# A change to a kernel

A Trainium2 kernel in raw Bass. Each change is traced through the code before it is run; then its result is given, and at the end why.

## The inputs

The reference program's inputs, by name, type and shape:

~~~text
L0_attn_hidden_states: float32 [4, 512, 512]
L0_attn_q_weight: float32 [512, 512]
L0_attn_q_scale: float32 [512]
L0_attn_k_weight: float32 [128, 512]
L0_attn_k_scale: float32 [128]
L0_attn_v_weight: float32 [128, 512]
L0_attn_v_scale: float32 [128]
L0_attn_o_weight: float32 [512, 512]
L0_attn_o_scale: float32 [512]
L0_ffn_w1: float32 [1792, 512]
L0_ffn_mean_w1: float32 [1792, 512]
L0_ffn_w2: float32 [512, 1792]
L0_ffn_mean_w2: float32 [512, 1792]
L0_ffn_w3: float32 [1792, 512]
L0_ffn_mean_w3: float32 [1792, 512]
~~~

## The kernel

This version passes the check below. Parts that the changes do not touch are left out, as marked.

~~~python
import numpy as np
import concourse.bass as bass
from concourse import mybir
from contextlib import ExitStack
FP32 = mybir.dt.float32
FP32R = mybir.dt.float32r
BF16 = mybir.dt.bfloat16
I32 = mybir.dt.int32
I8 = mybir.dt.int8
ALU = mybir.AluOpType
ACT = mybir.ActivationFunctionType
AX = mybir.AxisListType
P = 128
BATCH, SEQ, HID = 4, 512, 512
HEADS, KV_HEADS = 32, 8
HEAD_DIM = HID // HEADS
REP = HEADS // KV_HEADS
GROUPS = BATCH * KV_HEADS
INTER = 1792
KT = HID // P
TT = SEQ // P
NT = BATCH * TT
IT = INTER // P
QT, KTILE, VTILE, OT = 0, 4, 5, 6
WTILES = 10
BIT_IN = 768
EPS = 1e-5
FLT_MAX = float(np.finfo(np.float32).max)
GUARD = 1e6
SHIFT_MAX = 3e38
ROWS = 3 * HEAD_DIM
# ... lines 32 to 34 left out
RING3 = (4, 5, 7)
ITEMS = (KTILE, QT, VTILE, QT + 1, QT + 2, QT + 3)
# ... lines 37 to 50 stand in the diff
Q_RING = 3
V_SLOTS = 3
def positive(eng, sem, value):
    if not isinstance(value, int) or value > 0:
        eng.wait_ge(sem, value)
def settle(eng):
    eng.nop(nofuse=True)
Y_RING = 2
RING = 4
class Chain:
    def __init__(self, eng, sem):
        self.eng, self.sem, self.base, self.k, self.saved = eng, sem, 0, 0, 0
    def link(self, ins):
        ins.then_inc(self.sem, 1)
        self.k += 1
        self.eng.wait_ge(self.sem, self.base + self.k)
# ... lines 67 to 72 left out
def decoder_layer(nc, x, q_w, q_s, k_w, k_s, v_w, v_s, o_w, o_s, w1, m1, w2, m2, w3, m3, out):
    ctx = ExitStack()
    def sem(name):
        return ctx.enter_context(nc.semaphore(name))
    def sems(name, n):
        return [sem(f"{name}{i}") for i in range(n)]
# ... lines 79 to 86 left out
    ident = keep("ident", [P, P])
# ... lines 88 to 91 left out
    fac_row = keep("fac_row", [P, 2, KT, P])
# ... lines 93 to 103 left out
    k_slot = [mid(f"k_slot{s}", [P, SEQ], FP32R) for s in range(4)]
# ... lines 105 to 110 left out
        w_nat = sb("w_nat", [P, WTILES, HID])
        w_sgn = sb("w_sgn", [P, WTILES, HID], BF16)
    probs = [mid(f"probs{s}", [P, REP, SEQ]) for s in range(TT)]
    mid("below_late", [P, 1280])
    with ExitStack() as scope:
        sb = region(scope)
        xn = sb("xn", [P, TT, HID])
        signs = sb("signs_qkv", [P, KT, BIT_IN], FP32R)
        scl = sb("scl", [P, WTILES])
        wstat = sb("wstat", [P, 6, WTILES])
# ... lines 121 to 126 left out
        q_hi = [sb(f"q_hi{s}", [P, SEQ], FP32R) for s in range(Q_RING)]
        q_lo = [sb(f"q_lo{s}", [P, SEQ], FP32R) for s in range(Q_RING)]
        g_mask = [sb(f"g_mask{p}", [P, SEQ], I32) for p in range(2)]
        g_alt = [sb(f"g_alt{p}", [P, SEQ]) for p in range(2)]
# ... lines 131 to 141 left out
    an = late("an", [P, TT, HID])
    ah = late("ah", [P, KT, SEQ], FP32R)
    al = late("al", [P, KT, SEQ], FP32R)
    x1 = late("x1", [P, TT, HID])
    oy = late("oy", [P, SEQ])
    o_mask = late("o_mask", [P, SEQ], I32)
    o_alt = late("o_alt", [P, SEQ])
    st2 = late("st2", [P, TT, 6])
# ... lines 150 to 156 left out
    with ExitStack() as scope:
        sb = region(scope)
        gate = sb("gate", [P, SEQ])
        hh = [sb(f"hh{p}", [P, SEQ], FP32R) for p in range(2)]
        hl = [sb(f"hl{p}", [P, SEQ], FP32R) for p in range(2)]
        res = sb("res", [P, TT, HID])
    psum = ctx.enter_context(nc.psum_tensor("psum", [P, 8, 512], FP32))
    BANK = [psum[:, i, :] for i in range(8)]
    x_in = sems("x_in", BATCH)
# ... lines 166 to 171 stand in the diff
    sgnT_ok = sem("sgnT_ok")
    signs_ok = sem("signs_ok")
    fac_mm = sem("fac_mm")
    fac_ok = sem("fac_ok")
# ... lines 176 to 178 left out
    xn_ok = sem("xn_ok")
    xT_ok = sem("xT_ok")
    xe_ok = sem("xe_ok")
    xh_ok = sem("xh_ok")
    xl_ok = sem("xl_ok")
    q0_mm = sem("q0_mm")
    q_mm = sem("q_mm")
    y0_ok = sem("y0_ok")
    yq_ok = sem("yq_ok")
    mask_ok = sem("mask_ok")
    yg_ok = sem("yg_ok")
    qh_ok = sem("qh_ok")
    ql_ok = sem("ql_ok")
    part_out = sems("part_out", Q_RING)
    vT_mm = sem("vT_mm")
    v_ok = sem("v_ok")
    slot_in = sems("slot_in", 4)
    slot_init = sem("slot_init")
    first_in = sem("first_in")
# ... lines 198 to 215 left out
    an_in = sem("an_in")
    x_again = sem("x_again")
    rec_ok = sem("rec_ok")
    aT_ok = sem("aT_ok")
    ah_ok = sem("ah_ok")
# ... lines 221 to 226 stand in the diff
    ve2_ok = sem("ve2_ok")
    rstd2_ok = sem("rstd2_ok")
# ... lines 229 to 251 left out
    res_ok = sem("res_ok")
    out_done = sem("out_done")
# ... lines 254 to 262 stand in the diff
    NORM_STEP = KT + TT
    LAG = 4
    MT = KTILE + 2
# ... lines 266 to 275 left out
    STORES = 3 * 16
# ... lines 277 to 280 left out
    def first_heads(eng, part, jj, done):
        src = (q_hi, q_hi, q_lo)[part][1]
        for h in range(2):
            r = HALF * h + HEAD_DIM * part
            eng.dma_start(q_slot[0][r:r + HEAD_DIM, jj, :].bitcast(FP32),
                          src[HEAD_DIM * (2 * h + jj):HEAD_DIM * (2 * h + jj + 1)].bitcast(FP32)).then_inc(done, 16)
    def first_keys(eng, part):
# ... lines 288 to 294 stand in the diff
                          q_dram[g, 2 * h:2 * h + 2].rearrange("j r t -> r j t")).then_inc(done, 16)
            eng.dma_start(k_slot[s][HALF * h:HALF * h + ROWS].bitcast(FP32), k_dram[g]).then_inc(done, 16)
    def beside(g, kt):
# ... lines 298 to 303 stand in the diff
            if 0 <= at - ITEM_AT[i] < 2:
                return "item", b, i, at - ITEM_AT[i]
        if at == VT_AT:
# ... lines 307 to 310 left out
        for kt in range(TT):
# ... lines 312 to 342 left out
    def _(sp):
        def load_tokens(b, t0, tiles):
            sp.dma_start(xn[:, t0:t0 + tiles, :], x[b].rearrange("(t p) c -> p t c", p=P)[:, t0:t0 + tiles, :]
                         ).then_inc(x_in[b], 16)
        def store_item(b, i):
            c = 5 * b + i
            m = ITEMS[STORED[i]]
            hi, lo = q_hi[c % Q_RING][:].bitcast(FP32), q_lo[c % Q_RING][:].bitcast(FP32)
            g = KV_HEADS * b + 2 * m
            def place(r):
                if i == 0:
                    return k_dram[KV_HEADS * b:KV_HEADS * (b + 1), r:r + HEAD_DIM, :]
                return q_dram[g:g + 2, :, r:r + HEAD_DIM, :].rearrange("g j d t -> (g j) d t")
            sp.wait_ge(qh_ok, c + 1)
            sp.dma_start(place((0, HEAD_DIM)[i == 0]), hi).then_inc(part_out[c % Q_RING], 16)
            sp.dma_start(place((HEAD_DIM, 2 * HEAD_DIM)[i == 0]), hi).then_inc(part_out[c % Q_RING], 16)
            sp.wait_ge(ql_ok, c + 1)
            sp.dma_start(place((2 * HEAD_DIM, 0)[i == 0]), lo).then_inc(part_out[c % Q_RING], 16)
        def group_stored(g):
# ... lines 362 to 387 stand in the diff
        def load_shift(g, s):
            for part, ready in enumerate((sh_hi, sh_lo)):
                r = ROWS + part
                sp.wait_ge(ready, g + 1)
                sp.dma_start(q_slot[s][r:P:HALF].bitcast(FP32).rearrange("h j (t c) -> h (j t) c", c=P),
                             shift[s % 2][:, part, :].bitcast(FP32)).then_inc(shift_in[s], 16)
        def store_values(g, s):
            sp.wait_ge(u_ok, g + 1)
            sp.dma_start(u_dram.rearrange("b k r c t -> (b k r c) t")[bass.ds(P * g, P)], u_sb[s % 2][:]
                         ).then_inc(u_out[s % 2], 16)
# ... lines 398 to 405 stand in the diff
            sp.dma_start(dst[:, 2, :].rearrange("p (t c) -> p t c", c=P),
                         sources[2][:, bass.ds(e * P, P)].rearrange("(t p) c -> p t c", p=P)).then_inc(done, 16)
        def load_sums(b):
            settle(sp)
            for k in range(KT):
                sp.dma_start(sums[2 * REP * TT * k:2 * REP * TT * (k + 1)],
                             u_dram[bass.ds(b, 1), k, :, HEAD_DIM, :].rearrange("o r (q t) -> (o r) q t", q=TT)
# ... lines 413 to 446 left out
        def sp_group(g):
            b, at = divmod(4 * g, SLICES)
# ... lines 449 to 451 left out
            if g + 3 < GROUPS:
                positive(sp, t_mm, 16 * g)
                group_stored(g + 3)
# ... lines 455 to 468 stand in the diff
                load_difference(0, 1)
            elif g % 2 == 1 and g // 2 + 1 < IT:
                load_difference(g // 2 + 1, 0)
            elif g % 2 == 0 and g // 2 < IT:
                load_difference(g // 2, 1)
            if b == BATCH - 2 and at == SLICES - 12:
# ... lines 475 to 543 left out
    def _(pool):
        nc.gpsimd.memset(ident[:], 0.0).then_inc(const_ok, 1)
        pool.wait_ge(const_ok, 1)
        nc.gpsimd.affine_select(out=ident[:], in_=ident[:], compare_op=ALU.not_equal, fill=1.0, base=0,
                                pattern=[[-1, P]], channel_multiplier=1).then_inc(const_ok, 1)
        pool.wait_ge(const_ok, 2)
        nc.gpsimd.tensor_copy(ident16[:], ident[:]).then_inc(const_ok, 1)
# ... lines 551 to 556 stand in the diff
            nc.gpsimd.tensor_tensor(rstd[:, c], ve[:, c], half[:, c], ALU.pow).then_inc(rstd_ok, 1)
        token_factor(0)
        pool.wait_ge(rstd_ok, 1)
        for s in range(4):
            for h in range(2):
                nc.gpsimd.memset(k_slot[s][HALF * h + 32:HALF * h + HALF].bitcast(FP32), 1.0).then_inc(slot_init, 1)
        pool.wait_ge(slot_init, 8)
        for s in range(V_SLOTS):
            nc.gpsimd.memset(v_slot[s][:, :, HEAD_DIM:], 1.0).then_inc(slot_init, 1)
        def fill_values(g):
            nc.gpsimd.tensor_copy(v_slot[g % V_SLOTS][:, :, 0:HEAD_DIM], v_sb[:, g, :, :]).then_inc(vs_ok, 1)
        def norm_tokens(b, t):
            n = TT * b + t
            if t == 0:
                token_factor(b)
                pool.wait_ge(rstd_ok, b + 1)
# ... lines 573 to 588 stand in the diff
                pool.wait_ge(q_mm, NI * b)
            raw = xn[:, :, kt * P:(kt + 1) * P]
            hi, lo = [part[:, kt, :].rearrange("p (t c) -> p t c", c=P) for part in (xh, xl)]
            nc.gpsimd.tensor_copy(hi, raw).then_inc(xh_ok, 1)
            pool.wait_ge(xh_ok, 4 * b + kt + 1)
            nc.gpsimd.tensor_tensor(lo, raw, hi.bitcast(FP32), ALU.subtract).then_inc(xl_ok, 1)
        def guard_item(b, i):
            n, m = NI * b + i, ITEMS[i]
            y, alt, mask = yq[n % 2][:], g_alt[n % 2][:], g_mask[n % 2][:]
            pool.wait_ge(yq_ok, n + 1)
            if i == VALUES + 2:
                pool.wait_ge(vT_mm, b + 1)
            else:
                pool.wait_ge(ql_ok, 5 * b + (-1, 0, 1, 2, None, 3)[i])
            nc.gpsimd.tensor_scalar(alt, y, GUARD, -GUARD, ALU.min, ALU.max).then_inc(mask_ok, 1)
            nc.gpsimd.tensor_scalar(mask, y, wstat[:, 4, m:m + 1], 0.0, ALU.mult, ALU.is_equal).then_inc(mask_ok, 1)
        def split_item(b, i):
            c, n = 5 * b + STORED.index(i), NI * b + i
# ... lines 607 to 622 stand in the diff
                    pool.wait_ge(v_ok, (g + 2) // KV_HEADS + 1)
                fill_values(g + 2)
# ... lines 625 to 637 stand in the diff
        for g in range(GROUPS):
            for kt in range(TT):
# ... lines 640 to 661 left out
    def _(act):
        act.nop(nofuse=True).then_inc(silu_ok, CREDIT)
        def load_weight(src, t0, tiles, done):
# ... lines 665 to 674 stand in the diff
            n = SIGN_ORDER.index(m)
            act.wait_ge(sgnT_ok, n + 1)
            dst = signs[:, :, m * P:(m + 1) * P] if m < OT else signs_o[:, :, (m - OT) * P:(m - OT + 1) * P]
            src = BANK[SIGN_BANK[n % 2]].bitcast(BF16)[:, 0:HID].rearrange("p (t c) -> p t c", c=P)
            nc.scalar.activation(dst, src, ACT.Copy).then_inc(signs_ok, 1)
        def scale_item(b, i, bank, half=None):
            n = NI * b + i
            c = slice(0, SEQ) if half is None else slice(HSEQ * half, HSEQ * (half + 1))
            if half == 0:
                act.wait_ge(q0_mm, NI * (b - 1) + i + 1)
            else:
                act.wait_ge(q_mm, n + 1)
            positive(act, yg_ok, n + 1 - Y_RING)
# ... lines 688 to 742 stand in the diff
            if kind == "xT":
                kt = which[0]
                act.wait_ge(xT_ok, 4 * b + kt + 1)
                nc.scalar.activation(xn[:, :, kt * P:(kt + 1) * P], BANK[bank].rearrange("p (t c) -> p t c", c=P),
                                     ACT.Copy).then_inc(xe_ok, 1)
            elif kind == "item":
                scale_item(b, which[0], bank, which[1])
# ... lines 750 to 759 left out
        def act_slice(g, kt):
# ... lines 761 to 773 left out
            for e in range(IT):
# ... lines 775 to 778 left out
                if 3 <= k < 6:
                    nc.scalar.activation(mn[e % 2][:, k - 3, :], wn[e % 2][:, k - 3, :], ACT.Abs,
                                         accum_out=dsum[:, k - 3, e:e + 1]).then_inc(facc_ok, 1)
# ... lines 782 to 835 left out
    def _(dve):
        dve.nop(nofuse=True).then_inc(h_ok, CREDIT)
        dve.nop(nofuse=True).then_inc(hl_ok, CREDIT)
        dve.nop(nofuse=True).then_inc(res_ok, CREDIT)
# ... lines 840 to 846 stand in the diff
            dve.wait_ge(stat_ch, 9 * b + TT)
            for t in range(TT * b, TT * (b + 1)):
                v.bn_aggr(mv[:, t, :], stats[:, t, :]).then_inc(stat_ch, 1)
            dve.wait_ge(stat_ch, 9 * b + 2 * TT)
            c = slice(TT * b, TT * (b + 1))
            v.tensor_scalar(ve[:, c], mv[:, c, 1], EPS, None, ALU.add).then_inc(stat_ch, 1)
# ... lines 853 to 860 stand in the diff
            chain.link(v.tensor_tensor(wstat[:, 5, c], wstat[:, 1, c], scl[:, c], ALU.mult))
            chain.link(v.tensor_scalar(wstat[:, 0, c], wstat[:, 5, c], 0.0, 0.0, ALU.mult, ALU.is_equal))
            v.tensor_scalar(wstat[:, 4, c], wstat[:, 0, c], -1.0, 1.0, ALU.mult, ALU.add)
            v.tensor_scalar(wstat[:, 3, c], wstat[:, 5, c], -FLT_MAX, FLT_MAX, ALU.max, ALU.min).then_inc(oscale_ok, 1)
        for t in range(TT):
            token_stats(0, t)
        token_means(0)
        weight_scales(0)
        dve.wait_ge(rstd_ok, 1)
        for t in range(TT):
            v.tensor_scalar(xn[:, t, :], xn[:, t, :], mv[:, t, 0:1], rstd[:, t:t + 1], ALU.subtract, ALU.mult).then_inc(xn_ok, 1)
        weight_scales(1)
        dve.wait_ge(scl_in, 64)
        output_scales(slice(0, OT))
        dve.wait_ge(oscale_ok, 1)
        def select_item(b, i):
            n = NI * b + i
            dve.wait_ge(mask_ok, 2 * n + 2)
            settle(dve)
            v.copy_predicated(g_alt[n % 2][:], g_mask[n % 2][:], yq[n % 2][:]).then_inc(yg_ok, 1)
# ... lines 881 to 890 stand in the diff
        def lo_item(i):
            c = STORED.index(i)
            dve.wait_ge(qh_ok, c + 1)
            v.tensor_tensor(q_lo[c % Q_RING][:], g_alt[i % 2][:], q_hi[c % Q_RING][:].bitcast(FP32), ALU.subtract).then_inc(ql_ok, 1)
        for kt in range(KT):
            dve.wait_ge(xh_ok, kt + 1)
            v.tensor_tensor(xl[:, kt, :], BANK[kt], xh[:, kt, :].bitcast(FP32), ALU.subtract).then_inc(xl_ok, 1)
        guard(0)
# ... lines 899 to 907 stand in the diff
            pair = psum[:, 2 * jj:2 * jj + 2, :]
            column = nmx[g % 2][:].rearrange("p (h j t) -> p h j t", h=2, j=2)[:, :, jj, q]
            v.tensor_reduce(column, pair, AX.X, ALU.max, negate=True).then_inc(s_max, 1)
        def split_shift(g):
# ... lines 912 to 914 left out
            src = BANK[ring_bank(("max", g))][0:REP * TT, 0:P]
# ... lines 916 to 922 left out
        def attended(b, kt):
            if kt == 0:
                dve.wait_ge(an_in, 128 * (b + 1))
            v.tensor_tensor(an[:, kt, :], an[:, kt, :], al[:, kt, :].bitcast(FP32), ALU.mult).then_inc(aT_ok, 1)
        def lo_attended(b, kt):
            dve.wait_ge(ah_ok, 4 * b + kt + 1)
            v.tensor_tensor(al[:, kt, :], an[:, kt, :], ah[:, kt, :].bitcast(FP32), ALU.subtract).then_inc(al_ok, 1)
        def lo_norm(b, kt):
            dve.wait_ge(fxh_ok, 4 * b + kt + 1)
            v.tensor_tensor(fxl[:, kt, :], BANK[norm_bank(b, kt)], fxh[:, kt, :].bitcast(FP32), ALU.subtract
# ... lines 933 to 940 stand in the diff
        def guard_output(chain):
            y = oy[:]
            chain.link(v.tensor_tensor(o_alt[:], y, y, ALU.is_equal))
            chain.link(v.scalar_tensor_tensor(o_alt[:], o_alt[:], GUARD, y, ALU.mult, ALU.min))
            v.tensor_scalar(o_alt[:], o_alt[:], -GUARD, None, ALU.max)
            chain.link(v.scalar_tensor_tensor(o_mask[:], y, 0.0, row[1], ALU.mult, ALU.is_equal))
        def add_output(b, t, chain):
            settle(dve)
            chain.link(v.copy_predicated(o_alt[:], o_mask[:], oy[:]))
            if t == 0:
                dve.wait_ge(x_again, 32 * (b + 1))
# ... lines 952 to 957 stand in the diff
            add_output(b, t, chain)
        def second_norm(b, chain):
            settle(dve)
            for t in range(TT):
                last = v.bn_aggr(mv2[:, t, :], st2[:, t, :])
            chain.link(last)
            v.tensor_scalar(ve2[:], mv2[:, :, 1], EPS, None, ALU.add).then_inc(ve2_ok, 1)
# ... lines 965 to 970 left out
        c_chain = Chain(dve, c_ch)
        def weight_totals():
            dve.wait_ge(facc_ok, 3 * IT)
            v.tensor_reduce(dtot[:], dsum[:], AX.X, ALU.add).then_inc(dtot_ok, 1)
        def weight_means():
            dve.wait_ge(ctot_mm, 1)
            v.tensor_scalar(coeff[:], BANK[MEAN_BANK][:, 0:3], 1.0 / (INTER * HID), None, ALU.mult).then_inc(coeff_ok, 1)
        def dve_slice(g, kt):
            b, at = g // KV_HEADS, 4 * (g % KV_HEADS) + kt
# ... lines 980 to 1031 stand in the diff
        for e in range(IT):
            slot = e % RING
            dve.wait_ge(m_in[slot], 48 * (e // RING + 1))
            for k in range(3):
                v.scalar_tensor_tensor(stage[slot][:, k, :], sgn[:, e, k, :], coeff[:, k:k + 1], stage[slot][:, k, :],
                                       ALU.mult, ALU.add).then_inc(w_ok, 1)
# ... lines 1038 to 1090 left out
    def _(pe):
        pe.nop(nofuse=True).then_inc(d_mm, CREDIT)
        mm, tr = nc.tensor.matmul, nc.tensor.transpose
        pe.wait_ge(const_ok, 5)
        def transpose_signs(m):
            n = SIGN_ORDER.index(m)
            pe.wait_ge(sgn_ok, n + 1)
            positive(pe, signs_ok, n - 1)
            for kt in range(KT):
                last = tr(BANK[SIGN_BANK[n % 2]].bitcast(BF16)[:, kt * P:(kt + 1) * P], w_sgn[:, m, kt * P:(kt + 1) * P], ident16[:])
            last.then_inc(sgnT_ok, 1)
        def transpose_tokens(b, kt, bank):
            for t in range(TT):
                last = tr(BANK[bank][:, t * P:(t + 1) * P], xn[:, t, kt * P:(kt + 1) * P], ident[:])
            last.then_inc(xT_ok, 1)
        def project_item(b, i, bank, half=None):
# ... lines 1107 to 1109 left out
            for kt in range(KT):
                mm(BANK[bank][:, c], signs[:, kt, w], xh[:, kt, c], start=(kt == 0), stop=False)
                last = mm(BANK[bank][:, c], signs[:, kt, w], xl[:, kt, c], start=False, stop=(kt == KT - 1))
            last.then_inc(q0_mm if half == 0 else q_mm, 1)
        def transpose_values_in(b, bank):
            n = NI * b + VALUES
            pe.wait_ge(yg_ok, n + 1)
            for t in range(TT):
                last = tr(BANK[bank][:, t * P:(t + 1) * P], g_alt[n % 2][:, t * P:(t + 1) * P], ident[:])
            last.then_inc(vT_mm, 1)
# ... lines 1120 to 1154 stand in the diff
            if kind == "project":
                project(0, b, ring_bank(user))
                return
            if kind == "xT":
                if which[0] == 0:
                    pe.wait_ge(xn_ok, TT * (b + 1))
                transpose_tokens(b, which[0], ring_bank(user))
            elif kind == "item":
                if which[0] == 0:
                    pe.wait_ge(xl_ok, KT * (b + 1))
# ... lines 1165 to 1167 left out
        def scores(nn):
            g, q, jj = nn // 8, nn % 8 // 2, nn % 2
            s = g % 4
# ... lines 1171 to 1177 stand in the diff
                last = mm(BANK[2 * jj + h], q_slot[s][rows, jj, q * P:(q + 1) * P], k_slot[s][rows, :], start=True, stop=True)
            last.then_inc(s_mm, 1)
        def transpose_maxima(g):
            pe.wait_ge(s_max, 8 * g + 8)
            ring_free(pe, ("max", g))
            tr(BANK[ring_bank(("max", g))][0:REP * TT, 0:P], nmx[g % 2][:], ident[:]).then_inc(mT_ok, 1)
        def shifted_scores(g, kt, j):
# ... lines 1185 to 1188 left out
            h, jj = divmod(j, 2)
# ... lines 1190 to 1192 left out
        def weigh_values(g, kt):
# ... lines 1194 to 1197 left out
            for j in range(REP):
                last = mm(psum[32 * j:32 * j + 32, 6, :], v_slot[g % V_SLOTS][:, kt, :], probs[kt][:, j, :],
                          start=(kt == 0), stop=(kt == TT - 1))
            last.then_inc(pv_mm, 1)
        def project(b, t, bank):
# ... lines 1203 to 1207 left out
            for kt in range(KT):
                mm(BANK[bank], ah[:, kt, t * P:(t + 1) * P], signs_o[:, kt, :], start=(kt == 0), stop=False)
                last = mm(BANK[bank], al[:, kt, t * P:(t + 1) * P], signs_o[:, kt, :],
                          start=False, stop=(kt == KT - 1))
            last.then_inc(o_mm, 1)
        def transpose_norm(b, kt):
# ... lines 1214 to 1221 left out
            for t in range(TT):
                last = tr(BANK[norm_bank(b, kt)][:, t * P:(t + 1) * P], an[:, t, kt * P:(kt + 1) * P], ident[:])
            last.then_inc(x2T_mm, 1)
        def pe_slice(g, kt):
# ... lines 1226 to 1238 left out
            elif g > 0:
# ... lines 1240 to 1242 left out
            if 4 * g + kt == MEANS_SLICE:
                pe.wait_ge(dtot_ok, 1)
                pe.wait_ge(s_max, S_USES)
# ... lines 1246 to 1257 stand in the diff
        weigh_values(LAST_G, TT - 1)
        pe.wait_ge(u_ok, GROUPS)
        for e in range(IT):
            for k in range(3):
                pe.wait_ge(w_ok, 3 * e + k + 1)
                if e == 1 and k == 0:
                    pe.wait_ge(oy_ok, TT)
                if e >= 2:
                    pe.wait_ge(wT_ok, 3 * (e - 2) + k + 1)
                for t in range(TT):
                    last = tr(BANK[3 * (e % 2) + k][:, t * P:(t + 1) * P], stage[e % RING][:, k, t * P:(t + 1) * P], ident[:])
# ... lines 1269 to 1278 left out
        def gate_up(n, p, start=None):
            for k, (bank, used, done) in enumerate(((GATE, silu_ok, g_mm), (UP, h_ok, u_mm))):
                pe.wait_ge(wl_ok, 2 * n + k + 1)
                pe.wait_ge(used, CREDIT + n)
                for kt in range(KT):
                    c = slice(kt * P, (kt + 1) * P)
                    last = three(BANK[bank], wh[p][:, k, c], wl[p][:, k, c], fxh[:, kt, :], fxl[:, kt, :],
                                 kt == 0, kt == KT - 1)
                last.then_inc(done, 1)
        def down(n, p, first, final):
            pe.wait_ge(dl_ok, n + 1)
            pe.wait_ge(hl_ok, CREDIT + n + 1)
            for t in range(TT):
                c = slice(t * P, (t + 1) * P)
                last = three(BANK[DOWN + t], hh[p][:, c], hl[p][:, c], dh[p][:], dl[p][:], first, final)
# ... lines 1294 to 1340 left out
~~~

## The check

Each version is built for the chip and then run in the instruction-level simulator with its race detector on. The run must end, and the outputs must be finite and agree with the reference within bounds. A version can fail by a data race, a semaphore race, a deadlock, NaN or inf, wrong values, a read of memory that it has not written, or a refusal by the build. The simulator fills memory that was never written with NaN and refuses most reads of bytes that still belong to an earlier tile. The race detector takes semaphore waits and drains, with what follows from them, as order. Queue order serves between TensorE's matmuls and transposes, except in the row-tile case below; on another engine it does not order a compute instruction's write after an earlier compute instruction's read, whatever the distance. It also counts as data races, when nothing orders them, two engines on one PSUM bank and 32-partition quadrant, reads included; two matmuls from different row tiles of one tiling mode into one bank and quadrant; and two Pool instructions in which different Q7 cores both read or both write the same 16 partitions, the cores being counted from each operand's start partition. A wait on an engine's compute instruction covers its earlier compute instructions. Most reads of SBUF or PSUM bytes last written under another tensor's name are refused, padding included.

## Change 1, to the kernel above

~~~diff
--- before.py
+++ after.py
@@ -37,14 +37,17 @@
 VALUES = ITEMS.index(VTILE)
 STORED = tuple(i for i in range(len(ITEMS)) if i != VALUES)
 SLICES = KV_HEADS * TT
+LATER = (None, 3, 0, 0)
 XT_AT, SPLIT_AT, STATS_AT, AGGR_AT = 0, 1, 14, 18
 NORM_AT = (24, 26, 28, 30)
 ITEM_AT = tuple(5 + 3 * i for i in range(len(ITEMS)))
 GUARD_LAG, PRED_LAG = 2, 4
 VT_AT = 16
 STORE_AT = (8, 12, 16, 20, 24)
+TOKENS_AT = (4, 8)
+SELECT_AT = (2, 7)
 INVERT_AT, ATTENDED_AT = 27, 9
-PROJECT_AT = (15, 19, 23, 27)
+PROJECT_AT = (22, 24, 26, 28)
 HSEQ = SEQ // 2
 DIFF_AT = tuple(range(5, 112, 8))
 SIGN_LAG = 2
@@ -166,6 +169,7 @@
     w_in = sems("w_in", 3)
     scl_in = sem("scl_in")
     const_ok = sem("const_ok")
+    abs_ok = sem("abs_ok")
     wstat_ok = sem("wstat_ok")
     oscale_ok = sem("oscale_ok")
     sgn_ok = sem("sgn_ok")
@@ -221,6 +225,9 @@
     al_ok = sem("al_ok")
     o_mm = sem("o_mm")
     oy_ok = sem("oy_ok")
+    oeq_ok = sem("oeq_ok")
+    omask_ok = sem("omask_ok")
+    osel_ok = sem("osel_ok")
     x1_ok = sem("x1_ok")
     x1_out = sem("x1_out")
     c_ch = sem("c_ch")
@@ -254,9 +261,10 @@
     WEIGHT_SETS = ((KTILE, 2), (QT, 4), (OT, 4))
     SIGN_ORDER = (KTILE, VTILE, QT, QT + 1, QT + 2, QT + 3, OT, OT + 1, OT + 2, OT + 3)
     SIGN_BANK = (6, 7)
-    FAC_BANK = (4, 5)
-    FIRST_LOADS = 12 * 16
-    VT_BANK = 3
+    FAC_BANK = (6, 7)
+    FIRST_LOADS, FIRST_POOL = 8 * 16, 10 * 16
+    VT_BANK = 6
+    WARM = 40
     NI = len(ITEMS)
     LAST_G = GROUPS - 1
     GATE, UP, DOWN = 0, 1, 2
@@ -288,7 +296,7 @@
         src = (q_lo, q_hi, q_hi)[part][0]
         for h in range(2):
             r = HALF * h + HEAD_DIM * part
-            eng.dma_start(k_slot[0][r:r + HEAD_DIM, :].bitcast(FP32), src[0:HEAD_DIM].bitcast(FP32)).then_inc(slot_in[0], 16)
+            eng.dma_start(k_slot[0][r:r + HEAD_DIM, :].bitcast(FP32), src[0:HEAD_DIM].bitcast(FP32)).then_inc(first_in, 16)
     def load_group(eng, g, s, done):
         for h in range(2):
             eng.dma_start(q_slot[s][HALF * h:HALF * h + ROWS].bitcast(FP32),
@@ -298,6 +306,7 @@
         b, at = g // KV_HEADS + 1, 4 * (g % KV_HEADS) + kt
         if b == BATCH:
             return ("project", PROJECT_AT.index(at)) if at in PROJECT_AT else None
+        at -= LATER[b]
         if XT_AT <= at < XT_AT + KT:
             return "xT", b, at - XT_AT
         for i in range(len(ITEMS)):
@@ -362,26 +371,19 @@
             b, m = g // KV_HEADS, g % KV_HEADS // 2
             for i in (0, 1 + m):
                 sp.wait_ge(part_out[(5 * b + i) % Q_RING], stored(b, i))
+        for t in range(TT):
+            load_tokens(0, t, 1)
+        sp.dma_start(w_nat[:, QT:QT + 4, :], q_w.rearrange("(t p) c -> p t c", p=P)).then_inc(w_in[1], 16)
+        sp.wait_ge(xT_ok, KT)
         for t0 in range(0, TT, 2):
-            load_tokens(0, t0, 2)
-        sp.wait_ge(w_in[1], 16)
+            load_tokens(1, t0, 2)
         sp.dma_start(w_nat[:, OT:, :], o_w.rearrange("(t p) c -> p t c", p=P)).then_inc(w_in[2], 16)
         sp.wait_ge(slot_init, 8 + V_SLOTS)
-        sp.wait_ge(qh_ok, 1)
-        first_keys(sp, 1)
-        first_keys(sp, 2)
-        sp.wait_ge(ql_ok, 1)
-        first_keys(sp, 0)
         sp.wait_ge(qh_ok, 2)
         for part in range(2):
             first_heads(sp, part, 0, slot_in[0])
-        sp.wait_ge(ql_ok, 2)
-        first_heads(sp, 2, 0, slot_in[0])
         store_item(0, 0)
         store_item(0, 1)
-        sp.wait_ge(xT_ok, KT)
-        for t0 in range(0, TT, 2):
-            load_tokens(1, t0, 2)
         group_stored(1)
         load_group(sp, 1, 1, slot_in[1])
         store_item(0, 2)
@@ -398,8 +400,6 @@
         load_shift(0, 0)
         group_stored(2)
         load_group(sp, 2, 2, slot_in[2])
-        store_item(0, 3)
-        store_item(0, 4)
         def load_tile(e, dst, sources, done):
             for k in range(2):
                 sp.dma_start(dst[:, k, :], sources[k][bass.ds(e * P, P), :]).then_inc(done, 16)
@@ -455,14 +455,16 @@
                 load_group(sp, g + 3, (s + 3) % 4, slot_in[(s + 3) % 4])
             if g > 0:
                 store_values(g - 1, s + 3)
+            if g < 2:
+                store_item(0, 3 + g)
             if b + 1 < BATCH:
                 for i in range(5):
-                    if at == STORE_AT[i]:
+                    if at == STORE_AT[i] + (LATER[b + 1] + 3) // 4 * 4:
                         store_item(b + 1, i)
-            if b + 2 < BATCH and at == XT_AT + 4:
+            if b + 2 < BATCH and at == TOKENS_AT[0] + (LATER[b + 1] + 3) // 4 * 4:
                 sp.wait_ge(xl_ok, KT * (b + 2))
                 load_tokens(b + 2, 0, 2)
-            if b + 2 < BATCH and at == XT_AT + 8:
+            if b + 2 < BATCH and at == TOKENS_AT[1] + (LATER[b + 1] + 3) // 4 * 4:
                 load_tokens(b + 2, 2, 2)
             if g == 0:
                 load_difference(0, 0)
@@ -551,6 +553,9 @@
         nc.gpsimd.memset(half[:], -0.5).then_inc(const_ok, 1)
         nc.gpsimd.memset(ones[:], 1.0).then_inc(const_ok, 1)
         pool.wait_ge(const_ok, 5)
+        for src, t0, tiles in ((q_s, QT, 4), (k_s, KTILE, 1), (v_s, VTILE, 1), (o_s, OT, 4)):
+            nc.gpsimd.dma_start(scl[:, t0:t0 + tiles], src.rearrange("(t p) -> p t", p=P),
+                                allow_slow_non_contiguous=True).then_inc(scl_in, 16)
         def token_factor(b):
             pool.wait_ge(stat_ch, 9 * (b + 1))
             c = slice(TT * b, TT * (b + 1))
@@ -573,16 +578,6 @@
             nc.gpsimd.tensor_scalar(xn[:, t, :], xn[:, t, :], mv[:, n, 0:1], rstd[:, n:n + 1],
                                     ALU.subtract, ALU.mult).then_inc(xn_ok, 1)
         pool.wait_ge(slot_init, 8 + V_SLOTS)
-        pool.wait_ge(qh_ok, 2)
-        for part in range(2):
-            first_heads(nc.gpsimd, part, 1, first_in)
-        pool.wait_ge(ql_ok, 2)
-        first_heads(nc.gpsimd, 2, 1, first_in)
-        pool.wait_ge(v_ok, 1)
-        fill_values(0)
-        fill_values(1)
-        for t in range(TT):
-            norm_tokens(1, t)
         def split_tokens(b, kt):
             pool.wait_ge(xe_ok, 4 * (b - 1) + kt + 1)
             if kt == 0:
@@ -607,16 +602,61 @@
             pool.wait_ge(yg_ok, n + 1)
             if c >= Q_RING:
                 pool.wait_ge(part_out[c % Q_RING], STORES * (c // Q_RING))
+            if Q_RING <= c < Q_RING + 2:
+                pool.wait_ge(slot_in[0], FIRST_LOADS)
+                pool.wait_ge(first_in, FIRST_POOL)
             nc.gpsimd.tensor_copy(q_hi[c % Q_RING][:], g_alt[n % 2][:]).then_inc(qh_ok, 1)
             pool.wait_ge(qh_ok, c + 1)
             nc.gpsimd.tensor_tensor(q_lo[c % Q_RING][:], g_alt[n % 2][:], q_hi[c % Q_RING][:].bitcast(FP32), ALU.subtract
                                     ).then_inc(ql_ok, 1)
+        pool.wait_ge(qh_ok, 1)
+        first_keys(nc.gpsimd, 1)
+        first_keys(nc.gpsimd, 2)
+        pool.wait_ge(ql_ok, 1)
+        first_keys(nc.gpsimd, 0)
+        pool.wait_ge(qh_ok, 2)
+        for part in range(2):
+            first_heads(nc.gpsimd, part, 1, first_in)
+        guard_item(0, 3)
+        pool.wait_ge(v_ok, 1)
+        fill_values(0)
+        fill_values(1)
+        split_item(0, 3)
+        guard_item(0, 4)
+        split_item(0, 4)
+        for t in range(TT):
+            norm_tokens(1, t)
+        guard_item(0, 5)
         def difference(e, k):
             if k == 0:
                 pool.wait_ge(fw_in[e % 2], 96 * (e // 2 + 1))
             nc.gpsimd.tensor_tensor(wn[e % 2][:, k, :], wn[e % 2][:, k, :], mn[e % 2][:, k, :], ALU.subtract).then_inc(fd_ok, 1)
+        def attended_here(kt):
+            if kt == 0:
+                pool.wait_ge(an_in, 128)
+            nc.gpsimd.tensor_tensor(an[:, kt, :], an[:, kt, :], al[:, kt, :].bitcast(FP32), ALU.mult).then_inc(aT_ok, 1)
+        def lo_attended_here(kt):
+            pool.wait_ge(ah_ok, kt + 1)
+            nc.gpsimd.tensor_tensor(al[:, kt, :], an[:, kt, :], ah[:, kt, :].bitcast(FP32), ALU.subtract).then_inc(al_ok, 1)
+        def guard_here(t):
+            if t == 0:
+                pool.wait_ge(fac_ok, 2)
+            pool.wait_ge(oy_ok, t + 1)
+            nc.gpsimd.tensor_scalar(o_alt[:], oy[:], -FLT_MAX, None, ALU.is_ge).then_inc(oeq_ok, 1)
+            nc.gpsimd.tensor_tensor(o_mask[:].bitcast(FP32), oy[:], fac_row[:, 1, :, :].rearrange("p t c -> p (t c)"), ALU.mult
+                                    ).then_inc(omask_ok, 1)
+            pool.wait_ge(omask_ok, 2 * t + 1)
+            nc.gpsimd.tensor_scalar(o_mask[:], o_mask[:].bitcast(FP32), 0.0, None, ALU.is_equal).then_inc(omask_ok, 1)
+        def add_here(t):
+            if t == 0:
+                pool.wait_ge(x_again, 32)
+            pool.wait_ge(osel_ok, t + 1)
+            nc.gpsimd.tensor_tensor(x1[:, t, :], x1[:, t, :], o_alt[:], ALU.add).then_inc(x1_ok, 1)
+            pool.wait_ge(x1_ok, t + 1)
         def pool_slice(g, kt):
             b, at = g // KV_HEADS, 4 * (g % KV_HEADS) + kt
+            if 4 * g + kt == 3:
+                split_item(0, 5)
             if kt == 3 and g + 2 < GROUPS:
                 positive(pool, pv_mm, 4 * g)
                 if (g + 2) % KV_HEADS == 0:
@@ -625,13 +665,23 @@
             if b + 2 < BATCH and at in NORM_AT:
                 norm_tokens(b + 2, NORM_AT.index(at))
             if b + 1 < BATCH:
-                if SPLIT_AT <= at < SPLIT_AT + KT:
-                    split_tokens(b + 1, at - SPLIT_AT)
+                now = at - LATER[b + 1]
+                if SPLIT_AT <= now < SPLIT_AT + KT:
+                    split_tokens(b + 1, now - SPLIT_AT)
                 for i in range(NI):
-                    if at == ITEM_AT[i] + GUARD_LAG:
+                    if now == ITEM_AT[i] + GUARD_LAG:
                         guard_item(b + 1, i)
-                    if at == ITEM_AT[i] + PRED_LAG and i != VALUES:
+                    if now == ITEM_AT[i] + PRED_LAG and i != VALUES:
                         split_item(b + 1, i)
+            else:
+                if ATTENDED_AT <= at < ATTENDED_AT + KT:
+                    attended_here(at - ATTENDED_AT)
+                if ATTENDED_AT + 2 <= at < ATTENDED_AT + 2 + KT:
+                    lo_attended_here(at - ATTENDED_AT - 2)
+                if at - 3 in PROJECT_AT:
+                    add_here(PROJECT_AT.index(at - 3))
+                if at - 1 in PROJECT_AT:
+                    guard_here(PROJECT_AT.index(at - 1))
             for e in range(IT):
                 if 0 <= 4 * g + kt - DIFF_AT[e] < 3:
                     difference(e, 4 * g + kt - DIFF_AT[e])
@@ -665,10 +715,8 @@
             act.dma_start(w_nat[:, t0:t0 + tiles, :], src.rearrange("(t p) c -> p t c", p=P)).then_inc(done, 16)
         load_weight(k_w, KTILE, 1, w_in[0])
         load_weight(v_w, VTILE, 1, w_in[0])
-        load_weight(q_w, QT, 4, w_in[1])
-        for src, t0, tiles in ((q_s, QT, 4), (k_s, KTILE, 1), (v_s, VTILE, 1), (o_s, OT, 4)):
-            act.dma_start(scl[:, t0:t0 + tiles], src.rearrange("(t p) -> p t", p=P),
-                          allow_slow_non_contiguous=True).then_inc(scl_in, 16)
+        def magnitude(m):
+            nc.scalar.activation(w_sgn[:, m, :], w_nat[:, m, :], ACT.Abs, accum_out=wstat[:, 0, m:m + 1]).then_inc(abs_ok, 1)
         def sign_tile(m):
             nc.scalar.activation(w_sgn[:, m, :], w_nat[:, m, :], ACT.Sign, scale=wstat[:, 2, m:m + 1]).then_inc(sgn_ok, 1)
         def signs_out(m):
@@ -688,55 +736,58 @@
             nc.scalar.activation(yq[n % 2][:, c], BANK[bank][:, c], ACT.Copy, scale=wstat[:, 3, ITEMS[i]:ITEMS[i] + 1]
                                  ).then_inc(y0_ok if half == 0 else yq_ok, 1)
         def hi_item(i):
-            c = STORED.index(i)
             act.wait_ge(yg_ok, i + 1)
-            if c >= Q_RING:
-                act.wait_ge(part_out[c % Q_RING], STORES)
-                act.wait_ge(slot_in[0], FIRST_LOADS)
-                act.wait_ge(first_in, 96)
-            nc.scalar.activation(q_hi[c % Q_RING][:], g_alt[i % 2][:], ACT.Copy).then_inc(qh_ok, 1)
+            nc.scalar.activation(q_hi[STORED.index(i)][:], g_alt[i % 2][:], ACT.Copy).then_inc(qh_ok, 1)
         def values_out(b, bank):
             act.wait_ge(vT_mm, b + 1)
             nc.scalar.activation(v_sb[:, KV_HEADS * b:KV_HEADS * (b + 1), :, :],
                                  BANK[bank].rearrange("p (t h d) -> p h t d", t=TT, d=HEAD_DIM), ACT.Copy).then_inc(v_ok, 1)
+        act.wait_ge(w_in[0], 32)
+        for m in (KTILE, VTILE):
+            magnitude(m)
         act.wait_ge(wstat_ok, 1)
         for m in (KTILE, VTILE):
             sign_tile(m)
+        act.wait_ge(w_in[1], 16)
+        for m in range(QT, QT + 4):
+            magnitude(m)
         for m in (KTILE, VTILE):
             signs_out(m)
+        act.wait_ge(wstat_ok, 2)
+        sign_tile(QT)
         for kt in range(KT):
             act.wait_ge(xT_ok, kt + 1)
             nc.scalar.activation(xh[:, kt, :], BANK[kt], ACT.Copy).then_inc(xh_ok, 1)
-        act.wait_ge(wstat_ok, 2)
-        sign_tile(QT)
         signs_out(QT)
         act.wait_ge(oscale_ok, 1)
         scale_item(0, 0, 4)
         sign_tile(QT + 1)
+        scale_item(0, 1, 5)
         hi_item(0)
-        scale_item(0, 1, 5)
         sign_tile(QT + 2)
         hi_item(1)
+        act.wait_ge(ql_ok, 2)
+        for jj in range(2):
+            first_heads(act, 2, jj, slot_in[0])
+        signs_out(QT + 1)
         scale_item(0, 2, 4)
-        signs_out(QT + 1)
         signs_out(QT + 2)
         sign_tile(QT + 3)
         signs_out(QT + 3)
+        scale_item(0, 3, 5)
         values_out(0, VT_BANK)
-        scale_item(0, 3, 5)
-        hi_item(3)
+        act.wait_ge(w_in[2], 16)
+        for m in range(OT, WTILES):
+            magnitude(m)
         scale_item(0, 4, 4)
-        hi_item(4)
-        scale_item(0, 5, 5)
-        hi_item(5)
         act.wait_ge(wstat_ok, 3)
         for m in range(OT, WTILES):
             sign_tile(m)
-        for m in range(OT, WTILES):
             signs_out(m)
         for a in range(2):
             act.wait_ge(fac_mm, a + 1)
             nc.scalar.activation(fac_row[:, a, :, :].rearrange("p t c -> p (t c)"), BANK[FAC_BANK[a]], ACT.Copy).then_inc(fac_ok, 1)
+        scale_item(0, 5, 5)
         def beside_out(user):
             kind, b, *which = user
             bank = ring_bank(user)
@@ -840,7 +891,9 @@
         v = nc.vector
         chain = Chain(dve, dve_ch)
         def token_stats(b, t):
-            if t == 0:
+            if b == 0:
+                dve.wait_ge(x_in[0], 16 * (t + 1))
+            elif t == 0:
                 dve.wait_ge(x_in[b], 32)
             v.bn_stats(stats[:, TT * b + t, :], xn[:, t, :]).then_inc(stat_ch, 1)
         def token_means(b):
@@ -853,8 +906,7 @@
         def weight_scales(n):
             t0, tiles = WEIGHT_SETS[n]
             c = slice(t0, t0 + tiles)
-            dve.wait_ge(w_in[n], (32, 16, 16)[n])
-            chain.link(v.tensor_reduce(wstat[:, 0, c], w_nat[:, c, :], AX.X, ALU.add, apply_absolute_value=True))
+            dve.wait_ge(abs_ok, (2, 6, 10)[n])
             chain.link(v.tensor_scalar(wstat[:, 1, c], wstat[:, 0, c], 1.0 / HID, 1e-8, ALU.mult, ALU.max))
             v.reciprocal(wstat[:, 2, c], wstat[:, 1, c]).then_inc(wstat_ok, 1)
         def output_scales(c):
@@ -881,10 +933,8 @@
         def guard(i):
             y, alt, mask, m = yq[i % 2][:], g_alt[i % 2][:], g_mask[i % 2][:], ITEMS[i]
             dve.wait_ge(yq_ok, i + 1)
-            if i == VALUES + 2:
-                dve.wait_ge(vT_mm, 1)
-            elif i >= 2:
-                dve.wait_ge(ql_ok, (1, 2, None, 3)[i - 2])
+            if i >= 2:
+                dve.wait_ge(ql_ok, 1)
             v.tensor_scalar(alt, y, GUARD, -GUARD, ALU.min, ALU.max).then_inc(mask_ok, 1)
             v.tensor_scalar(mask, y, wstat[:, 4, m:m + 1], 0.0, ALU.mult, ALU.is_equal).then_inc(mask_ok, 1)
             select_item(0, i)
@@ -899,9 +949,10 @@
         lo_item(0)
         guard(1)
         lo_item(1)
+        for t in range(TT):
+            token_stats(1, t)
+        token_means(1)
         guard(2)
-        guard(3)
-        lo_item(3)
         def maxima(nn):
             g, q, jj = nn // 8, nn % 8 // 2, nn % 2
             dve.wait_ge(s_mm, nn + 1)
@@ -933,8 +984,6 @@
                             ).then_inc(fxl_ok, 1)
         row = [fac_row[:, a, :, :].rearrange("p t c -> p (t c)") for a in range(2)]
         def scale_output(b, t, bank):
-            if t == 0 and isinstance(b, int):
-                dve.wait_ge(fac_ok, 2)
             dve.wait_ge(o_mm, 4 * b + t + 1)
             v.tensor_tensor(oy[:], BANK[bank], row[0], ALU.mult).then_inc(oy_ok, 1)
             dve.wait_ge(oy_ok, 4 * b + t + 1)
@@ -952,6 +1001,17 @@
             v.tensor_tensor(x1[:, t, :], x1[:, t, :], o_alt[:], ALU.add).then_inc(x1_ok, 1)
             dve.wait_ge(x1_ok, 4 * b + t + 1)
             chain.link(v.bn_stats(st2[:, t, :], x1[:, t, :]))
+        def select_output(t):
+            dve.wait_ge(oeq_ok, t + 1)
+            c_chain.link(v.scalar_tensor_tensor(o_alt[:], o_alt[:], GUARD, oy[:], ALU.mult, ALU.min))
+            c_chain.link(v.tensor_scalar(o_alt[:], o_alt[:], -GUARD, None, ALU.max))
+            dve.wait_ge(omask_ok, 2 * t + 2)
+            settle(dve)
+            v.copy_predicated(o_alt[:], o_mask[:], oy[:]).then_inc(osel_ok, 1)
+            dve.wait_ge(osel_ok, t + 1)
+        def output_stats(t):
+            dve.wait_ge(x1_ok, t + 1)
+            c_chain.link(v.bn_stats(st2[:, t, :], x1[:, t, :]))
         def residual(b, t, chain):
             scale_output(b, t, 6 + t % 2)
             guard_output(chain)
@@ -980,52 +1040,50 @@
             n = 8 * g + 2 * kt + S_AHEAD
             if b == BATCH - 1 and at - 1 in PROJECT_AT:
                 t = PROJECT_AT.index(at - 1)
+                if t == 0:
+                    dve.wait_ge(fac_ok, 2)
                 scale_output(0, t, ring_bank(("project", t)))
             for a in range(2):
                 if n + a < S_USES:
                     maxima(n + a)
                 if a == 0 and b + 2 < BATCH:
-                    if STATS_AT <= at < STATS_AT + TT:
-                        token_stats(b + 2, at - STATS_AT)
-                    if at == AGGR_AT:
+                    now = at - LATER[b + 1]
+                    if STATS_AT <= now < STATS_AT + TT:
+                        token_stats(b + 2, now - STATS_AT)
+                    if now == AGGR_AT:
                         token_means(b + 2)
                 if a == 0 and b + 1 < BATCH:
                     for i in range(NI):
-                        if at == ITEM_AT[i] + PRED_LAG:
+                        if at - LATER[b + 1] == ITEM_AT[i] + PRED_LAG:
                             select_item(b + 1, i)
+            if 4 * g + kt == 2:
+                select_item(0, 5)
             if kt == 1 and g < LAST_G:
                 split_shift(g + 1)
             if b == BATCH - 2 and at == INVERT_AT:
                 invert_sums(0)
             if b == BATCH - 1:
-                if ATTENDED_AT <= at < ATTENDED_AT + KT:
-                    attended(0, at - ATTENDED_AT)
-                if ATTENDED_AT + 2 <= at < ATTENDED_AT + 2 + KT:
-                    lo_attended(0, at - ATTENDED_AT - 2)
                 if at - 2 in PROJECT_AT:
-                    guard_output(c_chain)
-                if at - 3 in PROJECT_AT:
-                    add_output(0, PROJECT_AT.index(at - 3), c_chain)
+                    select_output(PROJECT_AT.index(at - 2))
+                if at - 4 in PROJECT_AT:
+                    output_stats(PROJECT_AT.index(at - 4))
             if 4 * g + kt == TOTALS_SLICE:
                 weight_totals()
             if 4 * g + kt == COEFF_SLICE:
                 weight_means()
         for nn in range(S_AHEAD):
             maxima(nn)
-            if nn in (1, 3):
-                guard(4 + nn // 2)
-                lo_item(4 + nn // 2)
-            if nn == 4:
+            if nn in SELECT_AT:
+                select_item(0, 3 + SELECT_AT.index(nn))
+            if nn == 5:
                 weight_scales(2)
                 output_scales(slice(OT, WTILES))
             if nn == 8:
                 split_shift(0)
-            if 9 <= nn < 9 + TT:
-                token_stats(1, nn - 9)
-        token_means(1)
         for g in range(GROUPS):
             for kt in range(TT):
                 dve_slice(g, kt)
+        output_stats(TT - 1)
         second_norm(0, c_chain)
         dve.wait_ge(coeff_ok, 1)
         dve.wait_ge(fsgn_ok, 3 * IT)
@@ -1120,35 +1178,38 @@
         def first_item(i):
             positive(pe, yq_ok, i - 1)
             project_item(0, i, 4 + i % 2)
+        for _ in range(WARM):
+            tr(BANK[5][:, 0:P], ident[:], ident[:])
         for m in (KTILE, VTILE):
             transpose_signs(m)
-        pe.wait_ge(xn_ok, TT)
+        for t in range(TT):
+            pe.wait_ge(xn_ok, t + 1)
+            for kt in range(KT):
+                last = tr(BANK[kt][:, t * P:(t + 1) * P], xn[:, t, kt * P:(kt + 1) * P], ident[:])
+                if t == TT - 1:
+                    last.then_inc(xT_ok, 1)
+        transpose_signs(QT)
+        pe.wait_ge(signs_ok, 1)
         for kt in range(KT):
-            transpose_tokens(0, kt, kt)
-        pe.wait_ge(signs_ok, 1)
-        pe.wait_ge(xl_ok, KT)
+            pe.wait_ge(xl_ok, kt + 1)
         first_item(0)
-        transpose_signs(QT)
         pe.wait_ge(signs_ok, 3)
         first_item(1)
         first_item(2)
-        for m in (QT + 1, QT + 2, QT + 3):
-            transpose_signs(m)
-        transpose_values_in(0, VT_BANK)
-        pe.wait_ge(signs_ok, OT)
+        transpose_signs(QT + 1)
+        transpose_signs(QT + 2)
+        pe.wait_ge(signs_ok, 4)
         first_item(3)
-        pe.wait_ge(v_ok, 1)
         def output_signs():
+            pe.wait_ge(v_ok, 1)
             for m in range(OT, WTILES):
                 transpose_signs(m)
             pe.wait_ge(oscale_ok, 2)
-            pe.wait_ge(yq_ok, NI)
+            pe.wait_ge(signs_ok, WTILES)
             for a in range(2):
                 for t in range(KT):
                     last = tr(BANK[FAC_BANK[a]][:, t * P:(t + 1) * P], wstat[:, 3 + a, OT + t:OT + t + 1].to_broadcast([P, P]), ident[:])
                 last.then_inc(fac_mm, 1)
-            pe.wait_ge(signs_ok, WTILES)
-            pe.wait_ge(fac_ok, 2)
         def beside_in(user):
             kind, b, *which = user
             ring_free(pe, user)
@@ -1171,7 +1232,7 @@
             if nn % 8 == 0:
                 pe.wait_ge(slot_in[s], loaded(g))
                 if g == 0:
-                    pe.wait_ge(first_in, 96)
+                    pe.wait_ge(first_in, FIRST_POOL)
             positive(pe, s_max, nn - 1)
             for h in (1, 0):
                 rows = slice(HALF * h, HALF * h + ROWS)
@@ -1246,12 +1307,22 @@
                 mm(BANK[MEAN_BANK][:, 0:3], ones[:], dtot[:], start=True, stop=True).then_inc(ctot_mm, 1)
         for nn in range(S_AHEAD):
             scores(nn)
-            if nn in (1, 3):
-                first_item(4 + nn // 2)
+            if nn == 1:
+                transpose_signs(QT + 3)
+                pe.wait_ge(signs_ok, 5)
+                transpose_values_in(0, VT_BANK)
+            if nn == 3:
+                pe.wait_ge(signs_ok, OT)
+                first_item(4)
             if nn == 6:
                 output_signs()
             if nn == 8:
+                pe.wait_ge(yq_ok, 5)
                 transpose_maxima(0)
+            if nn == 9:
+                first_item(5)
+        pe.wait_ge(fac_ok, 2)
+        pe.wait_ge(yq_ok, NI)
         for g in range(GROUPS):
             for kt in range(TT):
                 pe_slice(g, kt)
~~~

### Trace

1. The hunks in order.
   - Constants: `LATER`, `TOKENS_AT`, `SELECT_AT`; `PROJECT_AT` moves to 22..28; `FAC_BANK` becomes (6, 7) and `VT_BANK` 6; `FIRST_LOADS` 128, `FIRST_POOL` 160.
   - New semaphores `abs_ok`, `oeq_ok`, `omask_ok`, `osel_ok`. `first_keys` now counts on `first_in`; `beside` is shifted by `LATER`.
   - SP: tokens of batch 0 load one tile per DMA on `x_in[0]`; Q weights move to SP; two stores move into `sp_group`.
   - Pool: scale loads, first keys and heads, guards and splits of items 3 to 5, and batch 0's attended, guard and add work.
   - ACT: weight magnitudes with `accum_out`, a new prologue order, and the lo heads.
   - DVE: `token_stats(0, t)` waits per tile, `token_stats(1, t)` moves before `guard(2)`, and selects are spread over the maxima.
   - PE: warm-up transposes, token-major transposes, and items 4 and 5 among the scores.

2. First-load counts. `first_keys` on Pool gives 3 parts x 2 halves x 16 = 96. `first_heads` on Pool for parts 0 and 1 gives 64. The sum is 160 = `FIRST_POOL`. On `slot_in[0]`, SP gives 64 and ACT's `first_heads(act, 2, jj, slot_in[0])` for two jj gives 64, so 128 = `FIRST_LOADS`. Both printed waits use the full totals. `loaded(g)` is left out.

3. Q ring. `STORED` is (0, 1, 3, 4, 5). `split_item(0, 3)` uses c = 2, a fresh slot. `split_item(0, 4)` uses c = 3, slot 0, and waits for `part_out[0]` at 48, `slot_in[0]` at 128 and `first_in` at 160. `split_item(0, 5)` uses c = 4, slot 1, with `part_out[1]` at 48. All direct readers of slots 0 and 1 are covered. `store_item(0, 3)` at g = 0 precedes `group_stored(4)` at g = 1, and `store_item(0, 4)` at g = 1 precedes `group_stored(6)` at g = 3, so SP does not block itself.

4. Banks 6 and 7. Sign index 4 (QT+2) uses bank 6 and index 5 (QT+3) bank 7. `transpose_values_in(0, 6)` follows `pe.wait_ge(signs_ok, 5)`, so ACT has read bank 6. `output_signs` opens with `pe.wait_ge(v_ok, 1)`, so `values_out` has left bank 6, and index 6 then writes it. The factor transposes follow `signs_ok` at `WTILES`. PE also waits for `fac_ok` 2 before the main loop. These closings hold.

5. Can the prologue hang? PE's `first_item(3)` needs `signs_ok` 4; ACT reaches that in `signs_out(QT + 1)` after its lo-head DMAs. ACT's `signs_out(QT + 3)` needs PE past `scores(1)`, which needs only first loads already issued. DVE's `select_item(0, 3)` after maxima 2 needs Pool's guard and `yq_ok` 4, which ACT supplies after `signs_out(QT + 3)`. `output_signs` after `scores(6)` needs `oscale_ok` 2, produced by DVE after maxima 5; `scores(6)` itself needs `s_max` 5. The DVE select for item 4 waits on Pool's `guard_item(0, 4)`, which needs `vT_mm` 1 and `yq_ok` 5, both earlier. No cycle is found.

6. Token loads. SP issues `load_tokens(0, t, 1)` for t = 0..3 with no wait between, each adding 16 to `x_in[0]`. DVE runs `dve.wait_ge(x_in[0], 16 * (t + 1))` and then reads `xn[:, t, :]`. At t = 0 the threshold is 16 while four DMAs can have posted up to 64 increments between them. Does queue order make the first 16 belong to tile 0? The Trainium skill's DMA page says the reverse: engines finish independently, completion is not FIFO per issuing engine, and two DMAs in flight on one semaphore let a wait pass before the earlier one has landed. For example, 15 increments of tile 0 and one of tile 1 meet the wait. Thresholds 16, 32 and 48 are open in this way; only 64 is exact. The earlier version waited for 32 out of 32, the total. This is a wait that different increments can meet, followed by a possibly early read.

7. `mask_ok` across engines. DVE's `guard(0)`, `guard(1)` and `guard(2)` give two increments each, and Pool's `guard_item(0, 3)` gives two more. DVE's `select_item(0, 2)` waits for 2 * 2 + 2 = 6. After `guard(1)` the value is 4. Is Pool's `guard_item(0, 3)` held until DVE's `guard(2)` is done? Its waits are `yq_ok` 4 and `ql_ok` (…)[3] = 2, plus the earlier `qh_ok` 2. `ql_ok` 2 comes from `lo_item(1)`, before DVE's new batch-1 statistics and `guard(2)`. `yq_ok` 4 comes from ACT's `scale_item(0, 3, 5)`, which waits for `q_mm` 4 and `yg_ok` 2, not 3. PE's `first_item(3)` waits for `yq_ok` 2 and `signs_ok` 4. `transpose_values_in`, which does wait for `yg_ok` 3, stands after the sign transpose that ACT needed, so it does not hold `yq_ok` 4. While DVE sits on `x_in[1]` in `token_stats(1, t)`, Pool can raise `mask_ok` from 4 to 6. DVE's wait for 6 can then be met before either write of `guard(2)` has completed. A second open semaphore count follows, with both counting engines unordered.

8. Other shared counts. `ql_ok` 3 from Pool follows `yg_ok` 4, which DVE issues after both `lo_item` calls, whose results ACT's and Pool's `ql_ok` waits already cover. `yg_ok` is incremented by DVE alone. `abs_ok` thresholds 2, 6, 10 come from ACT in sequence and match sets of 2, 4 and 4 tiles.

9. Batch 0 output on Pool. `guard_here(t)` waits for `oy_ok` t + 1 and issues one `oeq_ok` and two `omask_ok`; DVE waits for t + 1 and 2t + 2. `add_here` waits for `osel_ok` t + 1. With spacing 2, `guard_here(t+1)` at offset 3 follows `add_here(t)` at the same slice, so `o_alt` is reused after its add; `x1_ok` is waited for. All operands are SBUF, legal for Pool.

10. Weighing. The ring, bank and output checks close, and no hang appears. Two semaphore faults remain: `x_in[0]` at intermediate thresholds with four DMAs in flight, reached at the very first statistics, and `mask_ok` counted by DVE and Pool without order. Both are properties of the waits rather than of one timing, so a detector of ambiguous waits should report the first one early. An associated data race is the less direct description. The forecast is a semaphore race.

Verdict before the run: it fails with a semaphore race (chance of passing: 8 in 100).

### Result

The version failed with a semaphore race.

~~~text
SemaphoreRace: DVE (I-3526) waits for semaphore $100 x_in0 >= 16, which can be met by SP (I-52) (incremented it to 16) and also by SP (I-55) (incremented it to 64): on hardware the wait may pass after either.
~~~

## Trying a fix

Step 6 found it: `x_in0` collects four `load_tokens(0, t, 1)` transfers in flight, so DVE's `>= 16` (I-3526) can pass on pieces of SP's I-52 to I-55. Each tile needs its own count. Step 7's `mask_ok` slip is mended too: Pool's guard of item 3 must follow DVE's select of item 2.

~~~diff
--- before.py
+++ after.py
@@ -167,4 +167,5 @@
     BANK = [psum[:, i, :] for i in range(8)]
     x_in = sems("x_in", BATCH)
+    tok_in = [x_in[0]] + sems("tok_in", TT - 1)
     w_in = sems("w_in", 3)
     scl_in = sem("scl_in")
@@ -353,5 +354,5 @@
         def load_tokens(b, t0, tiles):
             sp.dma_start(xn[:, t0:t0 + tiles, :], x[b].rearrange("(t p) c -> p t c", p=P)[:, t0:t0 + tiles, :]
-                         ).then_inc(x_in[b], 16)
+                         ).then_inc(tok_in[t0] if b == 0 else x_in[b], 16)
         def store_item(b, i):
             c = 5 * b + i
@@ -618,4 +619,5 @@
         for part in range(2):
             first_heads(nc.gpsimd, part, 1, first_in)
+        pool.wait_ge(yg_ok, 3)
         guard_item(0, 3)
         pool.wait_ge(v_ok, 1)
@@ -893,5 +895,5 @@
         def token_stats(b, t):
             if b == 0:
-                dve.wait_ge(x_in[0], 16 * (t + 1))
+                dve.wait_ge(tok_in[t], 16)
             elif t == 0:
                 dve.wait_ge(x_in[b], 32)
~~~

Each batch 0 tile now has one DMA on its own semaphore, waited for at its full 16. `yg_ok` 3 comes after DVE's wait for `mask_ok` 6, so Pool cannot help to meet it; DVE's way there needs no later Pool work, so no cycle arises. The three added semaphores must fit the 256 on the core, of which some are reserved. The main risk is a further fault of this large change in lines left out, such as the ring of banks. Chance of passing: 64 in 100.

The patched version passed the check.

The pass confirms that the two mends together suffice in the check; it was not run on a chip, and neither mend was tested alone. Both loads and waits keep their tile-by-tile form, so this is a cure. The try's "must follow" is too strong: a separate count for the DVE guards would also serve. The `yg_ok` wait gives up the overlap of Pool's guard of item 3 with DVE's batch 1 statistics and `guard(2)`.

## Why change 1 failed

Step 6 gives the Trainium skill's DMA rule: an intermediate count on a semaphore shared by loads in flight does not say whose bytes have landed. By that page a chip could read stale bytes of `xn`.

For `mask_ok`, an increment that a wait did not count is safe only if ordered after the wait or after the increments counted. Before the change, DVE made all the first guards' increments itself, in order.

The trace in hindsight. The forecast was right. Step 6 decided it, with the pair of counts in the message.

Step 7's second fault is not named by the message and was not run alone, but the printed code supports it: neither `yq_ok` 4 nor `ql_ok` 2 waits for `guard(2)`.

Step 2 rightly marked `loaded(g)` as left out. The pass supports the finding of no hang in step 5.

To carry over. When a change splits a load into several DMAs in flight and makes the consumer wait piece by piece, check that each piece has its own semaphore; on a shared one only the full total is exact. When part of a counted job moves to another engine, check for each wait that the increments it does not count are ordered after the wait or after the increments it counts, or give them a separate semaphore.
